# State-space mixer and routed low-rank feed-forward over four sequences

A Trainium2 kernel in raw Bass, and a series of changes to it. Each change is traced through the code, then its result is given.

`make_plan` describes the whole computation as named pieces with an engine, a due time, needs and slots to take and give, and `arrange` simulates the five engines to fix one issue order per engine. Every engine block then walks its own list in `plan.work` and orders itself against the others with semaphore waits, whose values `done` looks up from the plan's counts. Units of the state recurrence pass through `fetch`, `drive` (POOL), `scan` (DVE), `turn` (PE) and `add`, `scale` and `sum` (DVE, ACT, POOL), while `beside` lays the projections, norms, routing and feed-forward products around them. Banks, scratch tiles, raw weights and split weights come from small slot pools of 3, 4, 4 and 4; the `raw` and `split` pools are handed out strictly in due order. Weights split on chip into a high and a low part are stored once in `split_dram` and loaded back for later uses.

## The inputs

The reference program's inputs, by name, type and shape:

~~~text
L0_attn_hidden_states: float32 [4, 512, 1024]
L0_attn_W_in: float32 [4096, 1024]
L0_attn_conv_w: float32 [2048, 4]
L0_attn_conv_b: float32 [2048]
L0_attn_Wx: float32 [96, 2048]
L0_attn_dt_ln_w: float32 [64]
L0_attn_b_ln_w: float32 [16]
L0_attn_c_ln_w: float32 [16]
L0_attn_Wdt: float32 [2048, 64]
L0_attn_dt_bias: float32 [2048]
L0_attn_A: float32 [2048, 16]
L0_attn_D_param: float32 [2048]
L0_attn_W_out: float32 [1024, 2048]
L0_ffn_W: float32 [1024, 1024]
L0_ffn_b: float32 [1024]
L0_ffn_A: float32 [64, 1024]
L0_ffn_B: float32 [1024, 64]
L0_ffn_gate_w: float32 [4, 1024]
L0_ffn_gate_b: float32 [4]
~~~

## The kernel

This version passes the check below. Parts that the changes do not touch are left out, as marked.

~~~python
from contextlib import ExitStack
import concourse.bass as bass
from concourse import mybir
F32 = mybir.dt.float32
F32R = mybir.dt.float32r
ALU = mybir.AluOpType
ACT = mybir.ActivationFunctionType
AX = mybir.AxisListType
P = 128
MIXER_EPS = 1e-6
LN_EPS = 1e-5
LORA_RANKS = (8, 16, 32, 64)
SOFTPLUS_CAP = 30.0
NSEQ, T, H, D, N, R = 4, 512, 1024, 2048, 16, 64
TT, HT, DT = T // P, H // P, D // P
GT = 4
NG = DT // GT
S = R + 2 * N
KC = 4
NR = len(LORA_RANKS)
WK = 4
IN_HEAD = range(DT)
def low_of(b, k):
    return ("x_low" if b else "x_first", (b, k))
UNITS = [(b, g, n) for b in range(NSEQ) for g in range(NG) for n in range(N)]
PER_SEQ = NG * N
BANKS, SCRATCH, RAW, SPLIT = 3, 4, 4, 4
DECAYS, TURNED, DRIVES = 3, 2, 3
ADDED = TT - 1
GATES_BEFORE = (4, 16, 8, 4)
TURN_FIRST, ADD_FIRST = 30, 4
ENGINES = ("PE", "DVE", "ACT", "POOL", "SP")
class Once:
    def __init__(self, engine):
        self.engine, self.reached = engine, {}
    def wait_ge(self, semaphore, value):
        if self.reached.get(id(semaphore), 0) < value:
            self.engine.wait_ge(semaphore, value)
            self.reached[id(semaphore)] = value
class Plan:
    DELAY = {"PE": 0.25, "DVE": 0.13, "ACT": 0.13, "POOL": 0.15, "SP": 2.0}
    def __init__(self):
        self.pieces, self.work = {}, {e: [] for e in ENGINES}
        self.count, self.total = {}, {}
        self.pools = {"bank": BANKS, "scratch": SCRATCH, "raw": RAW, "split": SPLIT}
        self.place, self.before, self.prior = {}, {}, {}
        self.weights = []
    def put(self, engine, due, us, stage, key, needs=(), take=(), give=(), spare=0, kb=0):
        assert (stage, key) not in self.pieces, (stage, key)
        self.pieces[stage, key] = dict(engine=engine, due=due, us=us, name=(stage, key), needs=list(needs), take=list(take),
                                       give=list(give), spare=spare, kb=kb, order=len(self.pieces))
    def arrange(self):
        def e_of(name):
            return self.pieces[name]["engine"]
        left = {name: 0 for name in self.pieces}
        then = {name: [] for name in self.pieces}
        to_give = {}
        for name, piece in self.pieces.items():
            for need in set(piece["needs"]):
                left[name] += 1
                then[need].append(name)
            for what in piece["give"]:
                to_give[what] = to_give.get(what, 0) + 1
        queues = {pool: sorted((p["due"], p["order"]) for p in self.pieces.values() if any(x == pool for x, _ in p["take"]))
                  for pool in ("raw", "split")}
        free = {pool: [(i, None, None) for i in range(size)] for pool, size in self.pools.items()}
        ready = {e: [] for e in ENGINES}
        at = {e: 0.0 for e in ENGINES}
        now, dma, ends, finished = 0.0, 0.0, [], 0
        for name, piece in self.pieces.items():
            if left[name] == 0:
                ready[piece["engine"]].append((piece["due"], piece["order"], name))
        while finished < len(self.pieces):
            for e in ENGINES:
                for entry in sorted(ready[e]) if at[e] <= now else []:
                    piece = self.pieces[entry[2]]
                    if at[e] > now or any(len(free[pool]) < piece["spare"] + sum(x == pool for x, _ in piece["take"]) or
                                          pool in queues and queues[pool][0] != entry[:2] for pool, _ in piece["take"]):
                        continue
                    ready[e].remove(entry)
                    for pool, holder in piece["take"]:
                        if pool in queues:
                            queues[pool].pop(0)
                        i, prior, by = free[pool].pop(0)
                        self.place[pool, holder], self.before[pool, holder], self.prior[pool, holder] = i, prior, by
                    stage, key = entry[2]
                    self.work[e].append((now, stage, key))
                    self.total[stage] = self.total.get(stage, 0) + 1
                    self.count[stage, key] = self.total[stage]
                    at[e] = now + piece["us"]
                    end = at[e] + self.DELAY[e]
                    if e == "SP":
                        dma = max(dma, at[e]) + piece["kb"] / 220.0
                        end = dma + self.DELAY[e]
                    ends += [(at[e], piece["order"], entry[2], True), (end, piece["order"], entry[2], False)]
            ends.sort()
            coming = [ends[0][0]] if ends else []
            coming += [at[e] for e in ENGINES if at[e] > now and ready[e]]
            assert coming, ("nothing can go on", now, {e: sorted(r)[:4] for e, r in ready.items()},
                            {p: len(f) for p, f in free.items()})
            now = min(coming)
            while ends and ends[0][0] <= now:
                _, _, name, issued = ends.pop(0)
                finished += not issued
                for follower in then[name]:
                    if issued != (e_of(name) == "PE" == e_of(follower)):
                        continue
                    left[follower] -= 1
                    if left[follower] == 0:
                        piece = self.pieces[follower]
                        ready[piece["engine"]].append((piece["due"], piece["order"], follower))
                for pool, holder in [] if issued else self.pieces[name]["give"]:
                    to_give[pool, holder] -= 1
                    if to_give[pool, holder] == 0:
                        free[pool].append((self.place[pool, holder], name, holder))
        self.span = now
def make_plan():
    plan = Plan()
    put = plan.put
    uses = {}
    def raw_weight(what, due, last, kb=256):
        n = uses[what] = uses.get(what, 0) + 1
        w = (what, n)
        plan.weights.append(dict(kind="raw", what=what, free=last, key=w))
        put("SP", due, 0.35, "raw_load", ("raw", w), take=[("raw", w)], kb=kb)
        return w
    def split_weight(what, due, last):
        n = uses[what] = uses.get(what, 0) + 1
        w, keep = (what, n), 2 if what[0] in IN_HEAD else 1
        plan.weights.append(dict(kind="split", what=what, free=last, key=w, keep=keep))
        if n > keep:
            put("SP", due - 3, 0.35, "w_load", w, [("w_store", (what, keep))], take=[("split", w)], kb=512)
            return w, ("w_load", w)
        put("SP", due - 6, 0.35, "raw_load", ("w", w), take=[("raw", w)], kb=256)
        put("ACT", due - 4, 0.53, "w_high", w, [("raw_load", ("w", w))], take=[("split", w)])
        put("POOL", due - 3, 1.23, "w_low", w, [("w_high", w)], give=[("raw", w)])
        if n == keep:
            put("SP", due, 0.35, "w_store", w, [("w_low", w)], give=[("split", w)], kb=512)
        return w, ("w_low", w)
    def split_product(stage, key, tile, due, needs, scratch):
        source, s = (lambda k: ("x1_low", (key[0], k))) if stage == "f_mm" else (lambda k: low_of(key[0], k)), key[0]
        for k in range(HT):
            if k % WK == 0:
                w, there = split_weight((tile, k // WK), due + k * 0.3, (stage, (*key, k + WK - 1)))
            put("PE", due + k * 0.3, 0.69, stage, (*key, k), [there, source(k), *(needs if k == 0 else [(stage, (*key, k - 1))])],
                take=[("bank", (stage, key))] if k == 0 else scratch if k == HT - 1 else [],
                give=[("split", w)] if k % WK == WK - 1 else [], spare=1 if k == 0 else 0)
    def products(b):
        return [(stage, (b, j, HT - 1)) for stage in ("u_mm", "g_mm") for j in range(DT)]
    def u_job(b, j, due):
        key = (b, j)
        split_product("u_mm", key, j, due, [], [("scratch", ("u", key))])
        put("ACT", due + 3, 0.69, "u_tap", key, [("u_mm", (b, j, HT - 1)), ("taps", 0)])
        put("DVE", due + 3.5, 2.18, "u_conv", key, [("u_tap", key)])
        put("ACT", due + 4, 0.53, "u_tanh", key, [("u_conv", key)])
        put("DVE", due + 4.5, 0.585, "u_silu", key, [("u_tanh", key)] + ([("o_mm", (b - 2, h, DT - 1)) for h in range(HT)] if b > 1 else []),
            give=[("bank", ("u_mm", key)), ("scratch", ("u", key))])
        return 8 * 0.69
    def g_job(b, j, due):
        key = (b, j)
        split_product("g_mm", key, DT + j, due, [], [("scratch", ("g", key))])
        put("ACT", due + 3, 0.5, "g_tanh", key, [("g_mm", (b, j, HT - 1))])
        put("DVE", due + 3.5, 0.57, "g_silu", key, [("g_tanh", key)], give=[("bank", ("g_mm", key))])
        put("SP", due + 4, 0.35, "g_store", key, [("g_silu", key)], give=[("scratch", ("g", key))], kb=256)
        return 8 * 0.69
    def ssm_job(b, due):
        whole = [("u_silu", (b, j)) for j in range(DT)]
        ws = [raw_weight(("w_x", i), due - 6, ("ssm_mm", (b, TT - 1)), 192) for i in range(DT // WK)]
        for tt in range(TT):
            put("PE", due + tt * 0.1, 3.6, "ssm_mm", (b, tt), whole + [("raw_load", ("raw", w)) for w in ws] if tt == 0 else
                [("ssm_mm", (b, tt - 1))], take=[("bank", ("ssm_mm", b))] if tt == 0 else [],
                give=[("raw", w) for w in ws] if tt == TT - 1 else [])
        put("ACT", due + 0.4, 0.5, "ssm_copy", b, [("ssm_mm", (b, TT - 1))] + ([("ssm_turn_b", b - 1)] if b else []) + (
            [("route_mask", b - 2)] if b > 1 else []), give=[("bank", ("ssm_mm", b))])
        put("DVE", due + 0.5, 3.0, "ssm_stat", b, [("ssm_copy", b)] + ([("ssm_turn_dt", b - 1)] if b else []) + (
            [("route_turn", b - 2)] if b > 1 else []))
        put("ACT", due + 0.6, 2.8, "ssm_sqrt", b, [("ssm_stat", b)])
        put("DVE", due + 0.7, 4.5, "ssm_norm", b, [("ssm_sqrt", b)])
        put("PE", due + 0.8, 0.45, "ssm_turn_dt", b, [("ssm_norm", b)], take=[("bank", ("ssm_turn_dt", b))])
        put("PE", due + 0.8, 0.45, "ssm_turn_b", b, [("ssm_norm", b)],
            take=[("bank", ("ssm_turn_b", b)), ("scratch", ("b_cols", b))])
        put("ACT", due + 0.9, 0.67, "dt_cols", b, [("ssm_turn_dt", b)] + ([("delta_mm", (b - 1, NG - 1, t)) for t in range(GT)] if b else []),
            give=[("bank", ("ssm_turn_dt", b))])
        put("ACT", due + 1.0, 0.67, "b_cols", b, [("ssm_turn_b", b)], give=[("bank", ("ssm_turn_b", b))])
        put("SP", due + 1, 0.35, "b_store", b, [("b_cols", b)], give=[("scratch", ("b_cols", b))], kb=32)
        return TT * 3.6 + 1.0
    def delta_job(b, g, half, due):
        tiles, old = (2 * half, 2 * half + 1), []
        if (b, g) >= (0, 2):
            b0, g0 = (b, g - 2) if g >= 2 else (b - 1, g + 2)
            old = [("decay", (UNITS.index((b0, g0, N - 1)), t)) for t in tiles] + [("du", (b0, g0))]
        beside = [("scan", (UNITS.index((b, g - 1, 4 * half + 1)), 0))] if g else []
        for t in tiles:
            key = (b, g, t)
            put("PE", due, 1.0, "delta_mm", key, [("dt_cols", b), *old, *beside, *[("delta_mm", (b, g, t - 1))] * (t % 2)],
                take=[("bank", ("delta_mm", (b, g, x))) for x in tiles] if t % 2 == 0 else [])
            put("DVE", due + 0.6, 0.645, "d_min", key, [("delta_mm", key), *old])
        put("ACT", due + 0.9, 2.3, "d_exp", (b, g, half), [("d_min", (b, g, t)) for t in tiles])
        put("ACT", due + 0.9, 2.6, "d_ln", (b, g, half), [("d_exp", (b, g, half))])
        for t in tiles:
            put("DVE", due + 1.2, 0.655, "d_max", (b, g, t), [("d_ln", (b, g, half))], give=[("bank", ("delta_mm", (b, g, t)))])
    def y_job(b, g, t, due):
        key, last = (b, g, t), UNITS.index((b, g, N - 1))
        put("SP", due - 3, 0.35, "g_load", key, [("g_store", (b, g * GT + t)), ("drive", last)],
            take=[("scratch", ("y", key))], spare=1, kb=256)
        put("PE", due, 0.45, "y_turn", key, [("add", (last, tt)) for tt in range(ADDED)] + [("sum", last)],
            take=[("bank", ("y_turn", key))])
        put("DVE", due + 0.3, 0.655, "y_skip", key, [("y_turn", key), ("du", (b, g))], give=[("bank", ("y_turn", key))])
        put("POOL", due + 2, 1.23, "y_gate", key, [("g_load", key), ("y_skip", key)], give=[("scratch", ("y", key))])
    def turn_back(name, s, h, due, needs):
        key = (s, h)
        product = ("bank", (name + "_mm", key))
        put("ACT", due, 0.56, name + "_copy", key, needs, give=[product])
        put("PE", due + 1, 0.45, name + "_turn", key, [(name + "_copy", key)], take=[("bank", (name + "_turn", key))],
            give=[("scratch", (name, key))])
        put("DVE", due + 1.5, 0.585, name + "_add", key, [(name + "_turn", key), ("rows_load", s)] + (
            [("x1_turn", (s, i)) for i in range(HT)] if name == "f" else []), give=[("bank", (name + "_turn", key))])
        return 0.45
    def out_job(s, h, due):
        key = (s, h)
        for k in range(DT):
            last = ("o_mm", (s, h, k | (WK - 1)))
            if k % WK == 0:
                w = raw_weight(("w_out", h, k // WK), due + 0.4 * k - 4, last)
            put("PE", due + 0.4 * k, 0.86, "o_mm", (s, h, k), [("raw_load", ("raw", w))] + (
                [("o_mm", (s, h, k - 1))] if k else [("y_gate", (s, j // GT, j % GT)) for j in range(DT)]),
                take=[("bank", ("o_mm", key))] if k == 0 else [("scratch", ("o", key))] if k == DT - 1 else [],
                give=[("raw", w)] if k % WK == WK - 1 else [], spare=1 if k == 0 else 0)
        return DT * 0.86 + turn_back("o", s, h, due + 6.5, [("o_mm", (s, h, DT - 1))])
    def ffn_job(s, h, due):
        split_product("f_mm", (s, h), 2 * DT + h, due, [("route_mm", (s, TT - 1))], [])
        put("PE", due + 3, 0.53, "f_lora", (s, h), [("lora_cols", s), ("f_mm", (s, h, HT - 1))], take=[("scratch", ("f", (s, h)))])
        return 8 * 0.69 + 0.53 + turn_back("f", s, h, due + 3.5, [("f_lora", (s, h))])
    def norm(name, s, due):
        added = [("o_add" if name == "ln1" else "f_add", (s, h)) for h in range(HT)]
        for i in range(TT):
            put("DVE", due + 0.1 * i, 1.4, name + "_stats", (s, i), added)
        put("DVE", due + 0.5, 0.3, name + "_var", s, [(name + "_stats", (s, i)) for i in range(TT)] + (
            [("ln1_norm", (s, TT - 1))] if name == "ln2" else [("ln2_norm", (s - 1, TT - 1))] if s else []))
        put("ACT", due + 0.6, 2.8, name + "_sqrt", s, [(name + "_var", s)])
        put("DVE", due + 0.7, 0.5, name + "_shift", s, [(name + "_sqrt", s)])
        for i in range(TT):
            put("ACT", due + 0.8 + 0.1 * i, 1.1, name + "_norm", (s, i), [(name + "_shift", s)])
    def x1_job(s, h, due):
        key = (s, h)
        old = products(s + 1) if s + 1 < NSEQ else [("f_mm", (s - 1, i, HT - 1)) for i in range(HT)]
        put("PE", due, 0.45, "x1_turn", key, [("ln1_norm", (s, TT - 1)), *old], take=[("bank", ("x1_turn", key))])
        put("ACT", due + 0.3, 0.59, "x1_high", key, [("x1_turn", key), *old])
        put("DVE", due + 0.6, 0.585, "x1_low", key, [("x1_high", key)], give=[("bank", ("x1_turn", key))])
        return 0.45
    def route_job(s, due):
        ws = [raw_weight(("route", i), due - 5, ("route_mm", (s, TT - 1)), 136) for i in range(HT // WK)]
        for tt in range(TT):
            put("PE", due + 0.1 * tt, 4.0, "route_mm", (s, tt), [("x1_low", (s, h)) for h in range(HT)] + [("raw_load", ("raw", w)) for w in ws]
                if tt == 0 else [("route_mm", (s, tt - 1))], take=[("bank", ("route_mm", s))] if tt == 0 else [],
                give=[("raw", w) for w in ws] if tt == TT - 1 else [])
        other = [("route_mask", s - 1)] if s == NSEQ - 1 else []
        put("ACT", due + 1, 0.45, "route_copy", s, [("route_mm", (s, TT - 1)), ("ssm_turn_b", min(s + 1, NSEQ - 1)), *other],
            give=[("bank", ("route_mm", s))])
        put("DVE", due + 1.2, 1.6, "route_max", s, [("route_copy", s)])
        put("ACT", due + 1.3, 0.3, "route_exp", s, [("route_max", s)])
        put("DVE", due + 1.4, 3.5, "route_pick", s, [("route_exp", s)])
        put("DVE", due + 1.5, 2.4, "route_mask", s, [("route_pick", s), ("ssm_turn_dt", min(s + 1, NSEQ - 1))] + (
            [("route_turn", s - 1)] if s == NSEQ - 1 else []))
        put("PE", due + 1.6, 0.45, "route_turn", s, [("route_mask", s)], take=[("bank", ("route_turn", s))])
        put("ACT", due + 1.7, 0.6, "lora_cols", s, [("route_turn", s)] + ([("f_lora", (s - 1, h)) for h in range(HT)] if s else []),
            give=[("bank", ("route_turn", s))])
        return TT * 4.0 + 0.45
    def beside(b):
        s, jobs = b - 1, []
        if 0 <= b < NSEQ:
            first = max(GATES_BEFORE[b], 8)
            jobs += [(5.5, lambda due, j=j: g_job(b, j, due)) for j in range(GATES_BEFORE[b], first)]
        if s >= 0:
            jobs += [(14.2, lambda due, h=h: out_job(s, h, due)) for h in range(HT)]
        if 0 <= b < NSEQ:
            jobs += [(5.5, lambda due, j=j: g_job(b, j, due)) for j in range(first, DT)]
        if s >= 0:
            jobs += [(4.0, lambda due: norm("ln1", s, due))]
            jobs += [(0.9, lambda due, h=h: x1_job(s, h, due)) for h in range(HT)]
            jobs += [(16.5, lambda due: route_job(s, due))]
            jobs += [(6.5, lambda due, h=h: ffn_job(s, h, due)) for h in range(HT)]
            jobs += [(0.0, lambda due: norm("ln2", s, due + 6))]
        if b + 1 < NSEQ:
            if b >= 0:
                jobs += [(4.0, lambda due: load_x(b + 1, due))]
            gates = GATES_BEFORE[b + 1] if b >= 0 else 0
            for j in range(DT):
                jobs += [(5.5, lambda due, j=j: u_job(b + 1, j, due))]
                jobs += [(5.5, lambda due, i=i: g_job(b + 1, i, due)) for i in range(j * gates // DT, (j + 1) * gates // DT)]
            jobs += [(20.0, lambda due: ssm_job(b + 1, due))]
            jobs += [(2.0, lambda due, half=half: delta_job(b + 1, 0, half, due)) for half in range(2)]
            jobs += [(5.5, lambda due, j=j: g_job(b + 1, j, due)) for j in range(gates, GATES_BEFORE[b + 1])]
        total, at = sum(cost for cost, _ in jobs), 0.0
        start, steps = (-150, 140) if b < 0 else (4 * PER_SEQ * b, 4 * PER_SEQ - 60)
        for cost, job in jobs:
            job(start + steps * at / total)
            at += cost
    def load_x(b, due):
        old = [("f_mm", (b - 2, h, HT - 1)) for h in range(HT)] if b > 1 else products(0) if b else []
        for k in range(HT):
            put("SP", due - 4 + 0.1 * k, 0.35, "raw_load", ("x", (b, k)), take=[("raw", (b, k))], kb=256)
            put("ACT", due + 0.1 * k, 0.62, "x_high", (b, k), [("raw_load", ("x", (b, k))), *old])
            put("POOL" if b else "DVE", due + 0.1 * k, 1.28 if b else 0.69, *low_of(b, k), [("x_high", (b, k))], give=[("raw", (b, k))])
    load_x(0, -200)
    put("SP", -185, 1.5, "consts", 0)
    put("DVE", -180, 0.5, "taps", 0, [("consts", 0)])
    put("SP", -20, 0.35, "rows_load", 0, kb=2048)
    for b in range(-1, NSEQ + 1):
        beside(b)
    for s in range(NSEQ):
        due = 4 * PER_SEQ * (s + 2) - 40
        put("SP", due, 0.35, "rows_store", s, [("ln2_norm", (s, TT - 1))], kb=2048)
        if s + 1 < NSEQ:
            put("SP", due + 1, 0.35, "rows_load", s + 1, [("rows_store", s)], kb=2048)
    for s, (b, g, n) in enumerate(UNITS):
        q = 4 * s
        put("SP", q - 10, 0.35, "fetch", s, [("b_store", b)] + ([("drive", s - 2)] if s > 1 else []), kb=256)
        if n == 0:
            put("POOL", q - 8.5, 4.95, "du", (b, g), [("d_max", (b, g, t)) for t in range(GT)] +
                [("u_silu", (b, g * GT + t)) for t in range(GT)] + ([("drive", s - 1)] if s else []))
            for half in range(2 if g else 0):
# ... lines 323 to 325 left out
        put("POOL", q - 8, 4.56, "drive", s, [("fetch", s), ("du", (b, g))] + (
            [("turn", (s - DRIVES, tt)) for tt in range(TT)] if s >= DRIVES else []))
        for t in range(GT):
            i = GT * s + t
# ... lines 330 to 332 left out
        for tt in range(TT):
            i = TT * s + tt
            reads = [("add", divmod(i - TURNED, TT)) if (i - TURNED) % TT < ADDED else ("scale", (i - TURNED) // TT)] if i >= TURNED else []
            put("PE", i + 4 - TURN_FIRST, 0.45, "turn", (s, tt), [("scan", (s, GT - 1)), *reads])
            fresh = [("ssm_norm", b)] + [("y_turn", (*UNITS[s - 1][:2], t)) for t in range(GT) if s and n == 0]
            if tt < ADDED:
                put("DVE", i + 5 - ADD_FIRST, 0.645, "add", (s, tt), [("turn", (s, tt)), *fresh] + ([("add", (s - 1, tt))] if n else []))
        put("ACT", q + 8, 0.575, "scale", s, [("turn", (s, ADDED)), *fresh] + (
            [("sum", s - 1)] if n > 1 else [("sum", s - 2)] if n == 1 and s > 1 else []))
        put("POOL", q + 8, 1.23, "sum", s, [("scale", s)] + ([("sum", s - 1)] if n > 1 else [])) if n else None
    plan.arrange()
    return plan
def build_mixer_ffn(nc, ins, out):
    x_rows, x_cols = ins["x_rows"], ins["x_cols"]
    plan = make_plan()
    place, before, count = plan.place, plan.before, plan.count
    with ExitStack() as ctx:
        def sbuf(name, shape, dtype=F32):
            return ctx.enter_context(nc.sbuf_tensor(name, shape, dtype))
        def psum(name, shape):
            return ctx.enter_context(nc.psum_tensor(name, shape, F32))
        def sem(name):
            return ctx.enter_context(nc.semaphore(name))
        b_rows_dram = nc.dram_tensor("b_rows", [NSEQ, N, T], F32, kind="Internal").ap()
        split_dram = nc.dram_tensor("w_split", [2 * DT + HT, HT // WK, P, 2, WK * P], F32, kind="Internal").ap()
        gates_dram = nc.dram_tensor("gates", [NSEQ, DT, P, T], F32, kind="Internal").ap()
# ... lines 359 to 366 left out
        b_bcast = [sbuf(f"b_bcast{i}", [P, T]) for i in range(2)]
        drive = [sbuf(f"drive{i}", [P, GT, T]) for i in range(DRIVES)]
        y_acc = sbuf("y_acc", [P, TT, GT * P])
        scratch = [sbuf(f"scratch{i}", [P, T]) for i in range(SCRATCH)]
# ... lines 371 to 401 left out
        DMAS = ("raw_load", "w_load", "w_store", "g_store", "g_load", "rows_load", "rows_store", "b_store", "fetch", "consts")
# ... lines 403 to 433 left out
        def read(s, tt):
            return done("add", (s, tt)) if tt < ADDED else done("scale", s)
        def done(stage, key):
            return landed[stage, key] if (stage, key) in landed else (signal[stage], count[stage, key])
# ... lines 438 to 443 left out
        CONSTS = 16 * len(consts)
# ... lines 445 to 451 left out
        def k_tiles(slot, cols=P):
            return slot[:, 0:WK * cols].rearrange("p (k m) -> p k m", k=WK)
# ... lines 454 to 457 left out
            def load_consts():
                for dst, src in consts:
                    engine.dma_start(dst, src).then_inc(const_loaded, 16)
# ... lines 461 to 532 left out
        def _(engine):
            e = Once(engine)
            def bank_of(stage, key):
                if before["bank", (stage, key)] is not None:
                    e.wait_ge(*done(*before["bank", (stage, key)]))
                return banks[place["bank", (stage, key)]]
            def turned(bank, tiles):
                for i, tile in enumerate(tiles):
                    last = engine.transpose(bank[0:tile.shape[1], i * P:(i + 1) * P], tile, identity[:, :])
                return last
            e.wait_ge(identity_made, 1)
            for _, stage, key in plan.work["PE"]:
                if stage == "turn":
# ... lines 546 to 550 left out
                    states = drive[s % DRIVES]
                    turned(state_banks[i % TURNED], [states[:, t, tt * P:(tt + 1) * P] for t in range(GT)]).then_inc(signal["turn"])
                elif stage in ("u_mm", "g_mm", "f_mm"):
                    b, j, k = key
# ... lines 555 to 565 left out
                    engine.matmul(bank[:, :], high[:, k % WK, :], cols_low[:, k, :], start=False, stop=False)
                    engine.matmul(bank[:, :], low[:, k % WK, :], cols_high[:, k, :], start=False, stop=last).then_inc(signal[stage])
                elif stage == "f_lora":
                    h = key[1]
# ... lines 570 to 572 left out
                    engine.matmul(bank[:, :], lora_b[half * R:(half + 1) * R, col:col + P],
                                  lora_cols[half * R:(half + 1) * R, :], start=False, stop=True).then_inc(signal["f_lora"])
                elif stage == "o_mm":
                    s, h, k = key
# ... lines 577 to 599 left out
                elif stage == "delta_mm":
# ... lines 601 to 605 left out
                    engine.matmul(bank[:, :], wdt[half * R:(half + 1) * R, col:col + P],
                                  dt_cols[half * R:(half + 1) * R, :], start=True, stop=True).then_inc(signal["delta_mm"])
                elif stage == "ssm_mm":
                    b, tt = key
# ... lines 610 to 634 left out
                elif stage == "route_mm":
                    s, tt = key
                    C = R + NR
# ... lines 638 to 658 left out
        def _(engine):
            e = Once(engine)
            linked = 0
            for _, stage, key in plan.work["DVE"]:
# ... lines 663 to 675 left out
                elif stage == "add":
                    s, tt = key
                    b, g, n = UNITS[s]
                    c, bank = c_rows[b % 2][:, tt, n:n + 1], state_banks[(TT * s + tt) % TURNED]
                    e.wait_ge(*done("turn", key))
                    e.wait_ge(*done("ssm_norm", b))
                    if n == 0:
# ... lines 683 to 853 left out
                elif stage == "route_mask":
                    e.wait_ge(*done("route_pick", key))
                    e.wait_ge(*done("ssm_turn_dt", min(key + 1, NSEQ - 1)))
                    if key == NSEQ - 1:
                        e.wait_ge(*done("route_turn", key - 1))
# ... lines 859 to 868 left out
        def _(engine):
            e = Once(engine)
            def scratch_of(holder):
                prior = before["scratch", holder]
                if prior is not None:
                    e.wait_ge(*done(*prior))
                return scratch[place["scratch", holder]]
            def products_done(b):
                for j in range(DT):
                    e.wait_ge(*done("u_mm", (b, j, HT - 1)))
                    e.wait_ge(*done("g_mm", (b, j, HT - 1)))
            for _, stage, key in plan.work["ACT"]:
# ... lines 881 to 888 left out
                elif stage == "scale":
                    b, g, n = UNITS[key]
                    bank = state_banks[(TT * key + ADDED) % TURNED]
                    e.wait_ge(*done("turn", (key, ADDED)))
                    e.wait_ge(*done("ssm_norm", b))
                    if n == 0 and key:
# ... lines 895 to 986 left out
                elif stage == "x1_high":
                    s, h = key
                    e.wait_ge(*done("x1_turn", key))
                    if s + 1 < NSEQ:
                        products_done(s + 1)
                    else:
# ... lines 993 to 995 left out
                elif stage == "route_copy":
                    C = R + NR
                    e.wait_ge(*done("route_mm", (key, TT - 1)))
                    e.wait_ge(*done("ssm_turn_b", min(key + 1, NSEQ - 1)))
                    if key == NSEQ - 1:
                        e.wait_ge(*done("route_mask", key - 1))
                    src = banks[place["bank", ("route_mm", key)]][:, 0:TT * C].rearrange("p (a c) -> p a c", a=TT)
                    engine.activation(narrow[:, :, 0:C], src, ACT.Copy).then_inc(signal["route_copy"])
                elif stage == "route_exp":
                    e.wait_ge(*done("route_max", key))
                    engine.activation(prob[:, :, :], score[:, :, :], ACT.Exp).then_inc(signal["route_exp"])
                elif stage == "lora_cols":
                    e.wait_ge(*done("route_turn", key))
                    if key:
                        for h in range(HT):
                            e.wait_ge(*done("f_lora", (key - 1, h)))
                    engine.activation(lora_cols[:, :], banks[place["bank", ("route_turn", key)]][:, :], ACT.Copy).then_inc(signal["lora_cols"])
                else:
                    raise AssertionError(stage)
        @block.gpsimd
        def _(engine):
            e = Once(engine)
            engine.memset(identity[:, :], 0.0).then_inc(identity_zeroed)
            e.wait_ge(identity_zeroed, 1)
            engine.affine_select(out=identity[:, :], in_=identity[:, :], compare_op=ALU.not_equal, fill=1.0, base=0,
                                 pattern=[[-1, P]], channel_multiplier=1).then_inc(identity_made)
            for _, stage, key in plan.work["POOL"]:
                if stage == "drive":
                    b, g, n = UNITS[key]
                    row = b_bcast[key % 2][:, :].unsqueeze(1).broadcast_to([P, GT, T])
                    e.wait_ge(*done("fetch", key))
                    e.wait_ge(*done("du", (b, g)))
                    if key >= DRIVES:
                        for tt in range(TT):
                            e.wait_ge(*done("turn", (key - DRIVES, tt)))
                    engine.tensor_tensor(drive[key % DRIVES][:, :, :], du[:, :, :], row, ALU.mult).then_inc(signal["drive"])
                elif stage == "sum":
                    total = y_acc[:, ADDED, :]
                    e.wait_ge(*done("scale", key))
                    if UNITS[key][2] > 1:
                        e.wait_ge(*done("sum", key - 1))
                    engine.tensor_tensor(total, total, scaled[:, :], ALU.add).then_inc(signal["sum"])
                elif stage == "du":
                    b, g = key
                    if (b, g) != (0, 0):
                        e.wait_ge(*done("drive", UNITS.index((b, g, 0)) - 1))
                    for t in range(GT):
                        j = g * GT + t
                        e.wait_ge(*done("d_max", (b, g, t)))
                        e.wait_ge(*done("u_silu", (b, j)))
                        m = engine.tensor_tensor(du[:, t, :], delta[:, g % 2, t, :], chan[b % 2][:, j, :], ALU.mult)
                    m.then_inc(signal["du"])
                elif stage == "y_gate":
                    b, g, t = key
                    y, gate = chan[b % 2][:, g * GT + t, :], scratch[place["scratch", ("y", key)]]
                    e.wait_ge(*done("g_load", key))
                    e.wait_ge(*done("y_skip", key))
                    engine.tensor_tensor(y, y, gate[:, :], ALU.mult).then_inc(signal["y_gate"])
                elif stage == "w_low":
                    pair = split[place["split", key]]
                    e.wait_ge(*done("w_high", key))
                    engine.tensor_tensor(pair[:, 1, :], raw[place["raw", key]][:, :], pair[:, 0, :].bitcast(F32),
# ... lines 1058 to 1065 left out
def kernel(**inputs):
# ... lines 1067 to 1069 left out
    P = 128
# ... lines 1071 to 1073 left out
    D = g["L0_attn_W_out"].shape[1]
    R = g["L0_attn_dt_ln_w"].shape[0]
    def lhs_tiles(w):
        m, k = w.shape
        return w.reshape(m // P, P, k // P, P).transpose(0, 3, 2, 1)
    def by_partition(v):
        return np.moveaxis(v.reshape(-1, P, *v.shape[1:]), 0, 1)
    def on_halves(w):
        return np.concatenate(np.split(w, 2, axis=1), axis=0)
    arrays = {
        "x_rows": x,
# ... lines 1085 to 1104 left out
    arrays = {f"in_{k}": np.ascontiguousarray(v) for k, v in arrays.items()}
    nc = bacc.Bacc("TRN2", target_bir_lowering=False, num_devices=1, dynamic_dma_scratch_size=64)
    ins = {k[3:]: nc.dram_tensor(k, v.shape, mybir.dt.from_np(v.dtype), kind="ExternalInput").ap()
           for k, v in arrays.items()}
    out = nc.dram_tensor("out", x.shape, F32, kind="ExternalOutput").ap()
    build_mixer_ffn(nc, ins, out)
    result = run_bass_kernel_spmd(nc, [arrays], core_ids=[0])
    return result.results[0]["out"]
~~~

## The check

Each version is built for the chip and then run in the instruction-level simulator with its race detector on. The run must end, and the outputs must be finite and agree with the reference within bounds. A version can fail by a data race (a PSUM bank conflict among them), a semaphore race, a deadlock, NaN or inf, wrong values, a read of memory that it has not written, or a refusal by the build. The simulator fills memory that was never written with NaN and refuses most reads of bytes that still belong to an earlier tile.

## Change 1, to the kernel above

~~~diff
--- before.py
+++ after.py
@@ -19,7 +19,7 @@
 KC = 4
 NR = len(LORA_RANKS)
 WK = 4
-IN_HEAD = range(DT)
+IN_HEAD = (*range(DT), *range(DT, DT + 4))
 def low_of(b, k):
     return ("x_low" if b else "x_first", (b, k))
 UNITS = [(b, g, n) for b in range(NSEQ) for g in range(NG) for n in range(N)]
@@ -50,8 +50,6 @@
         self.pieces[stage, key] = dict(engine=engine, due=due, us=us, name=(stage, key), needs=list(needs), take=list(take),
                                        give=list(give), spare=spare, kb=kb, order=len(self.pieces))
     def arrange(self):
-        def e_of(name):
-            return self.pieces[name]["engine"]
         left = {name: 0 for name in self.pieces}
         then = {name: [] for name in self.pieces}
         to_give = {}
@@ -92,7 +90,7 @@
                     if e == "SP":
                         dma = max(dma, at[e]) + piece["kb"] / 220.0
                         end = dma + self.DELAY[e]
-                    ends += [(at[e], piece["order"], entry[2], True), (end, piece["order"], entry[2], False)]
+                    ends.append((end, piece["order"], entry[2]))
             ends.sort()
             coming = [ends[0][0]] if ends else []
             coming += [at[e] for e in ENGINES if at[e] > now and ready[e]]
@@ -100,16 +98,14 @@
                             {p: len(f) for p, f in free.items()})
             now = min(coming)
             while ends and ends[0][0] <= now:
-                _, _, name, issued = ends.pop(0)
-                finished += not issued
+                _, _, name = ends.pop(0)
+                finished += 1
                 for follower in then[name]:
-                    if issued != (e_of(name) == "PE" == e_of(follower)):
-                        continue
                     left[follower] -= 1
                     if left[follower] == 0:
                         piece = self.pieces[follower]
                         ready[piece["engine"]].append((piece["due"], piece["order"], follower))
-                for pool, holder in [] if issued else self.pieces[name]["give"]:
+                for pool, holder in self.pieces[name]["give"]:
                     to_give[pool, holder] -= 1
                     if to_give[pool, holder] == 0:
                         free[pool].append((self.place[pool, holder], name, holder))
~~~

The change adds the first four gate weight tiles to `IN_HEAD`, so they are split on chip twice before being stored, and makes `arrange` release every follower, PE to PE included, when its predecessor completes. Two things are to be checked: whether `arrange` still places every piece with the `raw` and `split` queues in due order, and whether each `w_load` reads `split_dram` only after its tile's `w_store` has landed.

Each piece now leaves one entry in `ends`, at its completion. `left` starts at the number of distinct needs and every need subtracts 1 there, so a follower becomes ready exactly once; `finished += 1` and `give` also count once per piece. No edge is added: a PE follower of a PE piece is only released 0.25 later. `raw_load` is put without needs, so the `raw` head wants only a slot. On-chip splits sit at `due - 6` in `raw` and `due - 4` in `split`, hence in one order in both. A queue is popped only when `queues[pool][0]` equals the entry, so due order holds.

Tiles 16 to 19 give 8 half-tile weights with `keep` 2. Every entry of `GATES_BEFORE` is at least 4, so use 1 is put by `beside(-1)`, use 2 by `beside(0)`, use 3 by `beside(1)`. `if n == keep:` holds once, so each part of `split_dram` is written once. Uses 3 and 4 list `("w_store", (what, keep))`, a stage in `DMAS`, and `arrange` releases them only at its DMA's end. Each load is placed after its landed store, and the change leaves the wait that every `w_load` makes as it was.

Verdict: it passes the check.

Result: the version passed the check.

## Change 2, on top of change 1

This one passes the check and is taken as given; some later changes start from it.

~~~diff
--- before.py
+++ after.py
@@ -288,7 +288,7 @@
             jobs += [(2.0, lambda due, half=half: delta_job(b + 1, 0, half, due)) for half in range(2)]
             jobs += [(5.5, lambda due, j=j: g_job(b + 1, j, due)) for j in range(gates, GATES_BEFORE[b + 1])]
         total, at = sum(cost for cost, _ in jobs), 0.0
-        start, steps = (-150, 140) if b < 0 else (4 * PER_SEQ * b, 4 * PER_SEQ - 60)
+        start, steps = (-150, 140) if b < 0 else (4 * PER_SEQ * b, 4 * PER_SEQ - 36)
         for cost, job in jobs:
             job(start + steps * at / total)
             at += cost
~~~

## Change 3, on top of change 2

~~~diff
--- before.py
+++ after.py
@@ -1022,8 +1022,7 @@
                     e.wait_ge(*done("fetch", key))
                     e.wait_ge(*done("du", (b, g)))
                     if key >= DRIVES:
-                        for tt in range(TT):
-                            e.wait_ge(*done("turn", (key - DRIVES, tt)))
+                        e.wait_ge(*done("turn", (key - DRIVES, TT - 1)))
                     engine.tensor_tensor(drive[key % DRIVES][:, :, :], du[:, :, :], row, ALU.mult).then_inc(signal["drive"])
                 elif stage == "sum":
                     total = y_acc[:, ADDED, :]
~~~

The change makes `drive` on POOL wait for only the last `turn` of the unit that used its slot, instead of all `TT` turns. Two things are to be checked: whether `plan.work["PE"]` puts `turn` (s, TT - 1) after the other turns of every unit s, and whether reaching that count of `signal["turn"]` establishes that all earlier transposes have finished reading the `drive` slot.

With i = 4s + tt and `TURNED` 2, each `turn` needs the reader of turn i - 2. So (s, 0) needs `add` (s - 1, 2) on DVE, (s, 1) needs `scale` s - 1 on ACT, (s, 2) needs `add` (s, 0) and (s, 3) needs `add` (s, 1). No turn of a unit needs another on the opposite bank, and dues sort only pieces already ready. Where ACT finishes `scale` before DVE finishes `add` (s - 1, 2), PE can take (s, 1) first, DVE can add tile 1 before tile 0, and (s, 3) can be placed before (s, 2).

The Trainium skill's TensorE page says matmuls start and end in program order, so a count covers every transpose issued before it. In such a unit, where no turn of another unit crosses them, (s, 3) carries count 4s + 3 and (s, 2) count 4s + 4. POOL's wait for 4s + 3 leaves (s, 2) uncovered, and the `fetch` and `du` waits name no turn. That turn reads columns 256 to 383 of `drive[s % DRIVES]` while `drive` of s + 3 rewrites the whole slot. The write and the read are unordered.

Verdict: it fails with a data race.

Result: the version failed with a data race.

~~~text
RaceCondition: Single-core race (core 0)
WRITE(drive0) without proper synchronization with prior op READ(drive0) which is PE instruction #4955, but this WRITE is only synchronized with PE instructions through #4954.
Prior Instruction I-8012 :  PE Matmult wait:S[add_done]>=371 out=[dt.float32@state_t0_set:[[512, 128], [1, 128]]] in=[dt.float32@identity_set:[[128, 128], [1, 128]], dt.float32@drive0_set+256:[[2048, 128], [1, 128]]] start_tensor_calc=True stop_tensor_calc=True is_transpose=True tile_size=(128, 128) tile_position=(0, 0) 
Current Instruction I-26010 :  PL TensorTensor wait:S[turn_done]>=495 out=[dt.float32@drive0_set:[[2048, 128], [1, 2048]]] in=[dt.float32@delta_u_set:[[2048, 128], [1, 2048]], dt.float32@b_bcast0_set:[[512, 128], [0, 4], [1, 512]]] op=AluOpType.mult  update:S[drive_done]++1
~~~

## Change 4, to the kernel above

~~~diff
--- before.py
+++ after.py
@@ -19,7 +19,7 @@
 KC = 4
 NR = len(LORA_RANKS)
 WK = 4
-IN_HEAD = range(DT)
+IN_HEAD = (*range(DT), *range(DT, DT + 4))
 def low_of(b, k):
     return ("x_low" if b else "x_first", (b, k))
 UNITS = [(b, g, n) for b in range(NSEQ) for g in range(NG) for n in range(N)]
~~~

The change adds the first four gate weight tiles to `IN_HEAD`, so their first two uses are split on chip and `w_store` follows at the second. Two things are to be checked: whether each third use's `w_load` waits for the second use's `w_store` into `split_dram`, and whether the added `raw_load` and `w_high` pieces let the `raw` and `split` queues advance until `arrange` ends.

`IN_HEAD` gains tiles 16 to 19, which is 8 half-tile weights whose `keep` becomes 2. With every `GATES_BEFORE` entry at least 4, their uses for sequences 0, 1, 2 and 3 are put by `beside(-1)`, `beside(0)`, `beside(1)` and `beside(2)`. `if n == keep:` puts `w_store` only at use 2, needing `w_low`, so a part of `split_dram` is written once. Uses 3 and 4 meet `if n > keep:` and their `w_load` lists `("w_store", (what, keep))`. That is use 2's store, and `arrange` counts an SP need only when its DMA has ended.

Each use takes one `split` slot either way; at use 2 the taker changes from `w_load` at `due - 3` to `w_high` at `due - 4`. `raw` gains 8 entries at `due - 6`, and `raw_load` has no needs. `w_low` returns the raw slot, the fourth product the split slot. At use 1 that product is the only giver; at use 2 `w_store` is a second, and each subtracts 1 at completion. Both queues hold on-chip splits in one order, so they advance.

Verdict: it passes the check.

Result: the version passed the check.

## Change 5, on top of change 2

~~~diff
--- before.py
+++ after.py
@@ -19,7 +19,7 @@
 KC = 4
 NR = len(LORA_RANKS)
 WK = 4
-IN_HEAD = (*range(DT), *range(DT, DT + 4))
+IN_HEAD = range(DT)
 def low_of(b, k):
     return ("x_low" if b else "x_first", (b, k))
 UNITS = [(b, g, n) for b in range(NSEQ) for g in range(NG) for n in range(N)]
~~~

The change removes the first four gate weight tiles from `IN_HEAD`, so they are stored at their first use and loaded from `split_dram` from the second. Two things are to be checked: whether each second use's `w_load` starts only after the first use's `w_store` has landed, and whether a `split` slot is refilled only after both its last matmul and its `w_store` have read it.

With tiles 16 to 19 out of `IN_HEAD`, their `keep` is 1. Use 1, for sequence 0, is put by `beside(-1)` at dues from -150 to -10, and `if n == keep:` adds `w_store` there behind `w_low`. Use 2, for sequence 1, is put by `beside(0)` and takes the `w_load` branch with the need `("w_store", (what, keep))`, that is (what, 1). In `arrange` a store's `end` lies after 512 / 220 of transfer and a further 2.0, and only then is the need subtracted. `w_store` is put once per weight, so no later store touches the same part of `split_dram`.

At use 1 two pieces list `give=[("split", w)]`: the product with `k % WK == WK - 1` and `w_store`. `to_give` is 2, and `ends` in the version it starts from holds one entry per piece, so each subtracts 1 at completion. The slot reaches `free` only at zero, after both readers. `prior` names the former holder, whose `plan.weights` entry carries both `free=last` and `keep`. A refill is placed after both reads.

Verdict: it passes the check.

Result: the version passed the check.

## Change 6, to the kernel above

~~~diff
--- before.py
+++ after.py
@@ -1026,8 +1026,7 @@
                     e.wait_ge(*done("fetch", key))
                     e.wait_ge(*done("du", (b, g)))
                     if key >= DRIVES:
-                        for tt in range(TT):
-                            e.wait_ge(*done("turn", (key - DRIVES, tt)))
+                        e.wait_ge(*done("turn", (key - DRIVES, TT - 1)))
                     engine.tensor_tensor(drive[key % DRIVES][:, :, :], du[:, :, :], row, ALU.mult).then_inc(signal["drive"])
                 elif stage == "sum":
                     total = y_acc[:, ADDED, :]
~~~

The change replaces the POOL engine's waits for every `turn` of unit `key - DRIVES` before `drive` with one wait for the turn at `TT - 1`. Two things are to be checked: whether the count held for that turn covers the reads of the `drive` slot by the unit's other transposes, and whether `arrange` issues each unit's turns on PE with `TT - 1` last.

`turned` makes `GT` transposes per turn, and the last of them increments `signal["turn"]`. The Trainium skill's TensorE page says matmuls start and complete in program order, so a count proves every turn that PE issued earlier and none that it issued later. The single wait is enough by itself only if (s, 3) is the last turn of unit s on PE; `fetch` and `du` name no turn at all.

The needs do not make it last. Turn (s, 2) needs `add` (s, 0) and (s, 3) needs `add` (s, 1). Those follow turns (s, 0) and (s, 1), which need `add` (s - 1, 2) on DVE and `scale` s - 1 on ACT. Where ACT is done before DVE, the odd chain can run ahead: turn 1, tile 1's `add`, then turn 3, with turn 2 placed after it, at counts 4s + 3 and 4s + 4 where no turn of another unit crosses them. POOL goes on at 4s + 3 and its `tensor_tensor` rewrites all of `drive[key % DRIVES]`. Turn 2 may still be reading `states[:, t, tt * P:(tt + 1) * P]` there with tt = 2, and nothing orders that read before the write.

Verdict: it fails with a data race.

Result: the version failed with a data race.

~~~text
RaceCondition: Single-core race (core 0)
WRITE(drive2) without proper synchronization with prior op READ(drive2) which is PE instruction #2559, but this WRITE is only synchronized with PE instructions through #2558.
Prior Instruction I-5040 :  PE Matmult wait:S[add_done]>=152 out=[dt.float32@state_t0_set:[[512, 128], [1, 128]]] in=[dt.float32@identity_set:[[128, 128], [1, 128]], dt.float32@drive2_set+256:[[2048, 128], [1, 128]]] start_tensor_calc=True stop_tensor_calc=True is_transpose=True tile_size=(128, 128) tile_position=(0, 0) 
Current Instruction I-25403 :  PL TensorTensor wait:S[turn_done]>=203 out=[dt.float32@drive2_set:[[2048, 128], [1, 2048]]] in=[dt.float32@delta_u_set:[[2048, 128], [1, 2048]], dt.float32@b_bcast1_set:[[512, 128], [0, 4], [1, 512]]] op=AluOpType.mult  update:S[drive_done]++1
~~~
